# A change to a kernel

A Trainium2 kernel in raw Bass. Each change is traced through the code before it is run; then its result is given, and at the end why.

## The inputs

From the reference program:

~~~python
kernel_name = 'mk_macaron_d2_jaxref_r8_5f0de3'
~~~

The reference program's inputs, by name, type and shape:

~~~text
L0_attn_tokens: float32 [4, 512, 128]
L0_attn_norm_w: float32 [128]
L0_attn_Wq: float32 [128, 1024]
L0_attn_Wkv: float32 [128, 2048]
L0_attn_Wout: float32 [1024, 128]
L0_attn_Wg: float32 [128, 16]
L0_ffn_W1: float32 [512, 128]
L0_ffn_b1: float32 [512]
L0_ffn_W2: float32 [128, 512]
L0_ffn_b2: float32 [128]
L1_attn_ln_gamma: float32 [128]
L1_attn_ln_beta: float32 [128]
L1_attn_w_qkv: float32 [3072, 128]
L1_attn_w_out: float32 [128, 1024]
L1_attn_b_out: float32 [128]
L1_ffn_Wg: float32 [128, 8]
L1_ffn_bg: float32 [8]
L1_ffn_W1: float32 [8, 128, 512]
L1_ffn_W2: float32 [8, 512, 128]
L1_ffn_W3: float32 [8, 128, 512]
~~~

## The kernel

This version passes the check below. Parts that the changes do not touch are left out, as marked.

~~~python
import math
from contextlib import ExitStack
import concourse.bass as bass
from concourse import mybir
from concourse.bass import ds
F32 = mybir.dt.float32
F16 = mybir.dt.float16
BF16 = mybir.dt.bfloat16
I32 = mybir.dt.int32
U32 = mybir.dt.uint32
ALU = mybir.AluOpType
ACT = mybir.ActivationFunctionType
AX = mybir.AxisListType
PHASES = ("ffn", "attn0", "ffn", "moe", "attn1", "moe")
def macaron_block(nc: bass.Bass, ins, out, phases):
# ... lines 16 to 21 left out
    CH = 512
    NCH = TOK // CH
# ... lines 24 to 29 left out
    DFF = ins["L0_ffn_W1"].shape[0]
    FB = DFF // P
    EXPERTS, _, H = ins["L1_ffn_W1"].shape
# ... lines 33 to 39 left out
    W_UP = 64.0
    LN_EPS = 1e-5
    RMS_EPS = 2.0 ** -23
    Q_UP = W_UP * DH ** -0.5
# ... lines 44 to 47 left out
    with ctx:
# ... lines 49 to 65 left out
        before = sb("before", [P, P], F16)
# ... lines 67 to 72 left out
        b1t = sb("b1t", [P, FB, P], F16)
# ... lines 74 to 80 left out
        F1 = sb("F1", [P, FB, P], F16)
        F2 = sb("F2", [P, FB, D], F16)
# ... lines 83 to 134 left out
        HH_0 = carve([2, FB, CH], F16)
        HL_0 = carve([2, FB, CH], F16)
        f_in = carve([2, FB, P], F32)
        f_low = carve([2, FB, P], F32)
        used[0] = 0
        HH_1 = carve([FB, CH], F16)
        HL_1 = carve([FB, CH], F16)
# ... lines 142 to 255 left out
        s_ln_lo = sem("ln_lo")
        s_up_ps = sem("up_ps")
        s_h_hi = sem("h_hi")
        s_h_lo = sem("h_lo")
        s_dn_ps = sem("dn_ps")
        s_x_based = sem("x_based")
        s_x_ffn = sem("x_ffn")
# ... lines 263 to 340 left out
        wq0 = ins["L0_attn_Wq"]
        wkv0 = ins["L0_attn_Wkv"]
        wout0 = ins["L0_attn_Wout"].rearrange("(c p) n -> p c n", p=P)
        wqkv1 = ins["L1_attn_w_qkv"].rearrange("(c p) d -> p c d", p=P)
        wout1 = ins["L1_attn_w_out"]
        def staged(i):
            return stage[:, i // 2, (i % 2) * INNER:(i % 2 + 1) * INNER]
        heads = [(wq0, staged(0), WQh[:], WQl[:], Q_UP),
                 (wkv0[:, 0:INNER], staged(1), WKh[:], WKl[:], W_UP),
                 (wkv0[:, INNER:], staged(2), WVh[:], WVl[:], W_UP),
                 (wout0, staged(3).rearrange("p (c n) -> p c n", c=PAIRS), WOh[:], WOl[:], W_UP)]
        experts = []
        for w, h, l in (("L1_ffn_W1", E1h, E1l), ("L1_ffn_W3", E3h, E3l)):
            for e in range(0, EXPERTS, 4):
                experts.append((ins[w][e:e + 4].rearrange("e p h -> p e h"), h[:, e:e + 4, :], l[:, e:e + 4, :]))
        for e in range(0, EXPERTS, 4):
            experts.append((ins["L1_ffn_W2"][e:e + 4].rearrange("e (c p) d -> p e c d", p=P),
                            E2h[:, e:e + 4].rearrange("p e c d -> p e (c d)"),
                            E2l[:, e:e + 4].rearrange("p e c d -> p e (c d)")))
        def quarter(q):
            i, e = q // 4, q % 4
            return stage[:, i % 2, e * H:(e + 1) * H], experts[i][1][:, e], experts[i][2][:, e]
        NORM_ORDER = ((0, 0), (0, 1), (0, 2), (0, 3), (1, 0), (1, 1), (1, 2), (1, 3), (2, 0), (3, 0), (2, 1), (3, 1),
                      (2, 2), (2, 3), (3, 2), (3, 3), (4, 0), (4, 1), (4, 2), (4, 3), (5, 0), (5, 1), (5, 2), (5, 3))
        NORM_NO = {nc_: i + 1 for i, nc_ in enumerate(NORM_ORDER)}
        TP_BANK = {(0, 0): 2, (0, 1): 3, (0, 2): 2, (0, 3): 3, (1, 0): 2, (2, 3): 7, (3, 2): 7, (3, 3): 7, (4, 0): 7,
                   (5, 3): 7}
        NORM_IN_ATTENTION = (1, 4)
# ... lines 369 to 375 stand in the diff
                {5: ("turn", 4, 1), 8: ("turn", 4, 2), 10: ("turn", 4, 3), 13: ("turn", 5, 0), 14: ("route", 1, 0),
                 21: ("turn", 5, 1), 22: ("route", 1, 1), 29: ("turn", 5, 2), 30: ("route", 1, 2)})
        for c in range(3):
            for k in range(FB):
                FILL[0][14 + 8 * c + k + c // 2] = ("up", c, k)
        def fill(a, t):
            return FILL[a].get(t, (None, None, None))
        def fill_read(a, t):
# ... lines 384 to 389 stand in the diff
                return s_x_ffn, NCH * n + c + 1
            if kind == "gate":
                return s_g_exp, c + 1
            return s_r_lg, NCH * n + c + 1
        def tp_bank(n, c):
# ... lines 395 to 401 stand in the diff
        def gate_bank(c):
            return 1
        def route_bank(m, c):
            return 6 if c == NCH - 1 or (m, c) == (0, 2) else 1
        def qv_bank(a, p):
            return 6 if (a, p) == (1, 0) else 0
        def k_bank(a, p):
            return 7 if (a, p) == (1, 0) else 1
        def quarters(t):
            return (t - 2,) if 2 <= t < 26 else ()
        def late_k(a, t):
            p, m, s, v, o = items(t)
# ... lines 414 to 424 stand in the diff
            return tuple(t - lag if 0 <= t - lag < ITEMS else None for lag in LAGS)
        def seq_of(j):
            return j // PAIRS
        def run_items(body, turns):
            for t in turns:
                body(t)
        MAX_UNITS = (((3, 0),), ((2, 0), (0, 3 * P)), ((1, 0),))
        EXP_UNITS = (((0, 0),), ((1, 0), (3, 3 * P)), ((2, 0),))
        UNIT_AT = (0, CH, 2 * CH)
        UNIT_W = (CH, CH, 2 * P)
        KEY_AT = {k: UNIT_AT[u] + at for u, unit in enumerate(EXP_UNITS) for k, at in unit}
        TLAGS = (0, 1, 2, 3)
        OUT_LAG = 8
        def run_tiles(m, stages, carried):
            for t in range(ETILES + TLAGS[-1]):
                for f, lag in zip(stages, TLAGS):
                    if f is not None and 0 <= t - lag < ETILES:
                        f(t - lag, ETILES * m + t - lag)
                carried(m, t)
        def second_weights(i):
            bank = ps[:, 6 + i % 2, :]
            if i < 6:
                h_, l_, up = ((WQh, WQl, Q_UP), (WKh, WKl, W_UP), (WVh, WVl, W_UP))[i // 2]
                c = CH * (i % 2)
                return h_[:, c:c + CH], l_[:, c:c + CH], bank, up
            c = 4 * (i - 6)
            return WOh[:, c:c + 4], WOl[:, c:c + 4], bank.rearrange("p (c n) -> p c n", c=4), W_UP
        block = ctx.enter_context(nc.Block())
        @block.sync
        def _(sp):
# ... lines 455 to 461 left out
            sp.dma_start(f_in[:, 1], ins["L0_ffn_W2"].rearrange("p (c f) -> p c f", c=FB)).then_inc(s_f_in, 16)
# ... lines 463 to 471 left out
            for i, (src, hi, lo) in enumerate(experts):
                if i == 0:
                    sp.wait_ge(s_wa_lo, 2)
                elif i == 1:
# ... lines 476 to 497 left out
            def moe(n, m):
                for c in range(NCH):
                    sp.wait_ge(s_ln_xn, NORM_NO[n, c])
# ... lines 501 to 526 left out
        def _(pool):
# ... lines 528 to 539 left out
            def rstd_of(n, c):
                pool.wait_ge(s_ln_mv, NORM_NO[n, c])
# ... lines 542 to 551 left out
            def base_add(n, c, row):
                pool.wait_ge(s_ln_xn, NORM_NO[n, c])
# ... lines 554 to 634 left out
            def attention(a, turns=range(TURNS)):
                def body(t):
                    p, m, s, v, o = items(t)
                    if s is not None:
                        j = ITEMS * a + s
                        b = s & 1
                        for u in range(3 if s < ITEMS - 1 else 2):
# ... lines 642 to 644 left out
                            elif s == ITEMS - 1:
# ... lines 646 to 713 left out
            moe(0)
            base_add(4, 0, bout[:])
            attention(1)
            moe(1)
        @block.scalar
        def _(act):
            a_ = nc.scalar
            a_.dma_start(X[:, 0:TPC, :], tokens.rearrange("b (t p) d -> p (b t) d", p=P)[:, 0:TPC, :]).then_inc(s_x_in[0], 16)
            for r in (0, 32):
                a_.dma_start(T32[r:r + 1], ins["L0_ffn_b1"].rearrange("(a n) -> a n", a=1)).then_inc(s_b1_in, 16)
            def normed(n, c):
                act.wait_ge(s_ln_rstd, NORM_NO[n, c])
                for t in range(TPC * c, TPC * (c + 1)):
                    ins_ = a_.activation(XN[:, t, :], X[:, t, :], ACT.Identity, scale=rstd[:, t:t + 1],
                                         bias=shift[:, t:t + 1])
                ins_.then_inc(s_ln_xn, 1)
            def turned_x(n, c):
                act.wait_ge(s_ln_tp, NORM_NO[n, c])
                o = XTh[:, c * CH:(c + 1) * CH]
                bank = ps[:, tp_bank(n, c), :]
                if n == 1:
                    ins_ = a_.activation(o, bank, ACT.Copy, scale=normw[:])
                elif n == 4:
                    ins_ = a_.activation(o, bank, ACT.Identity, scale=gamma[:], bias=beta[:])
                else:
                    ins_ = a_.activation(o, bank, ACT.Copy)
                ins_.then_inc(s_ln_hi, 1)
# ... lines 741 to 749 stand in the diff
                act.wait_ge(s_f_tp, k + 1)
                a_.activation((F1, F2)[k][:].rearrange("p a b -> p (a b)"), ps[:, 1 + 3 * k, :], ACT.Copy
                              ).then_inc(s_f_got, 1)
            def gate_exp(c):
                act.wait_ge(s_g_ps, c + 1)
                a_.activation(gates[:, TPC * c:TPC * (c + 1), :].rearrange("p a b -> p (a b)"),
                              ps[:, gate_bank(c), 0:TPC * HEADS], ACT.Exp, scale=-1.0 / W_UP).then_inc(s_g_exp, 1)
            def head_high(i):
                _, src, hi, _, up = heads[i]
                act.wait_ge(s_wa_in[i], 16)
                ins_ = a_.activation(hi, src, ACT.Copy, scale=up)
                if i < 2:
                    ins_.then_inc(s_wa_hi, 1)
                else:
                    a_.activation(src, src, ACT.Copy, scale=up).then_inc(s_e_up, 1)
            def quarter_high(q):
                src, hi, _ = quarter(q)
                act.wait_ge(s_e_in[q // 4 % 2], 16 * (q // 8 + 1))
                a_.activation(hi, src, ACT.Copy, scale=W_UP)
                a_.activation(src, src, ACT.Copy, scale=W_UP).then_inc(s_e_up, 1)
            b1r = b1t[:].rearrange("p a b -> p (a b)")
            act.wait_ge(s_b1_set, 1)
            act.wait_ge(s_b1_in, 32)
            for r in (0, 32):
                ins_ = a_.activation(b1r[r:r + 1], T32[r:r + 1], ACT.Copy, scale=W_UP)
            ins_.then_inc(s_b1_set, 1)
            normed(0, 0)
            turned_x(0, 0)
# ... lines 778 to 791 stand in the diff
                    ternary(1)
                if c < 2:
                    normed(0, c + 2)
                if c == 1:
                    head_high(0)
                if c == 2:
                    normed(1, 0)
                    head_high(1)
            act.wait_ge(s_wa_in[4], 32)
            a_.activation(WGh[:], wg_in[:, 0:HEADS], ACT.Copy, scale=W_UP).then_inc(s_wa_hi, 1)
            a_.activation(RGh[:], wg_in[:, HEADS:HEADS + EXPERTS], ACT.Copy, scale=W_UP).then_inc(s_wa_hi, 1)
            def chosen_exp(m, h):
                w = PARTS * m + h
                act.wait_ge(s_r_exp, 2 * w + 1)
                a_.activation(wts[:, 1, :], wts[:, 0, :], ACT.Tanh, scale=0.5).then_inc(s_r_exp, 1)
            def attention(a, turns=range(TURNS)):
                base = a * ITEMS
                act.wait_ge(s_att_set, 1)
                def body(t):
                    p, m, s, v, o = items(t)
                    def exps(u):
                        j = base + s
                        act.wait_ge(s_st_ps, 3 * j + u + 1)
                        if s >= 1:
                            act.wait_ge(s_pl, 3 * (j - 1) - a + u + 1)
                        a_.activation(P32[:, :, UNIT_AT[u]:UNIT_AT[u] + UNIT_W[u]], ps[:, 4:6, 0:UNIT_W[u]], ACT.Exp,
                                      bias=lift[:]).then_inc(s_ex_p, 1)
                    def p_high():
# ... lines 820 to 850 left out
                        a_.activation(VH[:, p % RING, :, :, 0:DH],
                                      ps[:, qv_bank(a, p), :].rearrange("p (a b c) -> p a b c", a=TPB, b=2), ACT.Copy,
                                      scale=1.0 / W_UP).then_inc(s_v_hi, 1)
                    def minus_max():
                        j = base + m
                        act.wait_ge(s_nm_ps, j + 1)
                        if m >= 2:
                            act.wait_ge(s_st_ps, 3 * (j - 2) + 3)
                        a_.activation(NM[:, m & 1], ps[:, 2, :], ACT.Copy, scale=-1.0).then_inc(s_nm_sb, 1)
                    kind, n, c = fill(a, t)[:3]
                    last = s == ITEMS - 1
                    if s is not None:
                        exps(0)
                    if last:
                        p_high()
                    if p is not None:
                        q_high()
                        if not late_k(a, t):
                            k_high()
                    if o is not None:
                        turned_high()
                    if s is not None:
                        exps(1)
                        if late_k(a, t):
                            k_high()
                        if last:
                            p_high_last(1)
                        else:
# ... lines 879 to 886 stand in the diff
                        exps(2)
                    if last:
                        p_high_last(2)
                    if m is not None:
                        minus_max()
                    if p is not None:
                        v_high()
                    if t - 1 in STATS[a]:
                        normed(*STATS[a][t - 1])
                    if a == 0 and t == 0:
                        head_high(3)
                    if a == 0:
                        for q in quarters(t):
                            quarter_high(q)
                    if t == TURNS - 3:
                        chosen_exp(a, 0)
                run_items(body, turns)
            def carried(m, t):
                if m == 0:
                    if t == 0:
                        normed(2, 3)
                    if t == 2:
                        turned_x(2, 3)
                    if t in (3, 4):
                        hidden_high(1, 3, 2 * t - 6)
                        hidden_high(1, 3, 2 * t - 5)
                    if t == 5:
                        normed(3, 2)
                    if t == 6:
                        turned_x(3, 2)
                    if t == 8:
                        normed(3, 3)
                    if t == 9:
                        turned_x(3, 3)
# ... lines 921 to 926 left out
                    if t == 42:
                        turned_x(4, 0)
                    if t == 44:
                        attention(1, range(1))
                else:
                    if t == 0:
                        normed(5, 3)
                    if t == 1:
                        turned_x(5, 3)
                    if t == 4:
                        chosen_exp(1, 1)
            def second_high(i):
                act.wait_ge(s_w_tp, i + 1)
                hi, lo, src, up = second_weights(i)
                a_.activation(hi, src, ACT.Copy, scale=up).then_inc(s_w_hi, 1)
            def moe(m):
# ... lines 943 to 948 left out
                def gate(t, w):
# ... lines 950 to 967 left out
                run_tiles(m, (token_high, gate, product_high, result), carried)
# ... lines 969 to 984 left out
        def _(dve):
            v_ = nc.vector
            step = stepper(dve, s_dve_step)
            def stats(n, c):
                if n == 0:
                    dve.wait_ge(s_x_in[c], 16)
                elif n in (1, 3):
                    dve.wait_ge(s_x_ffn, NCH * (n // 2) + c + 1)
                elif n == 4:
# ... lines 994 to 1002 left out
            def turned_x(n, c):
                dve.wait_ge(s_ln_hi, NORM_NO[n, c])
                h = XTh[:, c * CH:(c + 1) * CH]
                l = XTl[:, c * CH:(c + 1) * CH]
                src = ps[:, tp_bank(n, c), :]
                if n == 1:
                    ins_ = v_.scalar_tensor_tensor(l, src, normw[:], h, ALU.mult, ALU.subtract)
                elif n == 4:
                    step(v_.tensor_scalar(T32[:], src, gamma[:], beta[:], ALU.mult, ALU.add))
                    ins_ = v_.tensor_tensor(l, T32[:], h, ALU.subtract)
                else:
                    ins_ = v_.tensor_tensor(l, src, h, ALU.subtract)
                ins_.then_inc(s_ln_lo, 1)
            def hidden_low(f, c, k):
                u, hi, lo = hidden(f, c, k)
                dve.wait_ge(s_h_hi, u + 1)
                v_.scalar_tensor_tensor(lo, ps[:, up_bank(f, c, k), :], 0.0, hi, ALU.max, ALU.subtract
                                        ).then_inc(s_h_lo, 1)
            def x_ffn(f, c):
                dve.wait_ge(s_dn_ps, NCH * f + c + 1)
                dve.wait_ge(s_x_based, NCH * f + c + 1)
                xs = X[:, TPC * c:TPC * (c + 1), :]
                v_.scalar_tensor_tensor(xs, ps[:, dn_bank(f, c), :].rearrange("p (t d) -> p t d", t=TPC), 0.5, xs,
                                        ALU.mult, ALU.add).then_inc(s_x_ffn, 1)
            def head_low(i):
                _, src, hi, lo, up = heads[i]
                dve.wait_ge(s_wa_hi, i + 1)
                v_.scalar_tensor_tensor(lo, src, up, hi, ALU.mult, ALU.subtract).then_inc(s_wa_lo, 1)
# ... lines 1031 to 1040 left out
                dve.wait_ge(s_r_lg, NCH * m + c + 1)
                step(v_.tensor_tensor(lg, lg, bgate[:].unsqueeze(1).broadcast_to([P, TPC, EXPERTS]), ALU.add))
                for t in range(TPC * c, TPC * (c + 1)):
                    ins_ = v_.max(top8[:, t, :], logits[:, t, :])
                step(ins_)
                for t in range(TPC * c, TPC * (c + 1)):
                    ins_ = v_.max_index(idx8[:, t, :], top8[:, t, :], logits[:, t, :])
                step(ins_)
            def ternary(k):
                step(v_.tensor_scalar(f_low[:, k], f_in[:, k], fsm[:, k, 3:4], None, ALU.is_lt))
                v_.scalar_tensor_tensor(f_in[:, k], f_in[:, k], fsm[:, k, 2:3], f_low[:, k], ALU.is_gt, ALU.subtract
                                        ).then_inc(s_f_tern, 1)
            stats(0, 0)
            dve.wait_ge(s_f_in, 32)
            for k in range(2):
                v_.tensor_reduce(fsm[:, k, 0:1], f_in[:, k], AX.XY, ALU.add, apply_absolute_value=True
                                 ).then_inc(s_f_abs, 1)
            stats(0, 1)
            dve.wait_ge(s_f_sum, 1)
            step(v_.tensor_scalar(fsm[:, :, 1], ps[:, 0, 0:2], 1.0 / (DFF * D), 1e-5, ALU.mult, ALU.add))
            v_.tensor_scalar(fsm[:, :, 2], fsm[:, :, 1], 0.5, None, ALU.mult)
            step(v_.tensor_scalar(fsm[:, :, 3], fsm[:, :, 1], -0.5, None, ALU.mult))
            ternary(0)
            b1r = b1t[:].rearrange("p a b -> p (a b)")
            dve.wait_ge(s_b1_set, 2)
            v_.scalar_tensor_tensor(b1r[32:33], T32[32:33], W_UP, b1r[32:33], ALU.mult, ALU.subtract).then_inc(s_b1_set, 1)
            turned_x(0, 0)
            stats(0, 2)
# ... lines 1069 to 1082 stand in the diff
                    head_low(0)
                if c == 2:
                    head_low(1)
            def gate_low():
                dve.wait_ge(s_wa_hi, 4)
                v_.scalar_tensor_tensor(WGl[:], wg_in[:, 0:HEADS], W_UP, WGh[:], ALU.mult, ALU.subtract).then_inc(s_wa_lo, 1)
                v_.scalar_tensor_tensor(RGl[:], wg_in[:, HEADS:HEADS + EXPERTS], W_UP, RGh[:], ALU.mult, ALU.subtract
                                        ).then_inc(s_wa_lo, 1)
            def x_moe(m, c):
                xs = X[:, TPC * c:TPC * (c + 1), :]
                dve.wait_ge(s_y_got[c], 16 * TOPK * (m + 1))
                for j in range(TOPK):
                    if j == 0:
                        dve.wait_ge(s_x_half, NCH * m + c + 1)
                    else:
                        dve.wait_ge(s_x_moe, TOPK * (NCH * m + c) + j)
                    v_.tensor_tensor(xs, xs, Yt[:, c, j], ALU.add).then_inc(s_x_moe, 1)
            def attention(a, turns=range(TURNS)):
                base = a * ITEMS
                fb = 2 * ITEMS * a
                dve.wait_ge(s_att_set, 1)
                def body(t):
                    p, m, s, v, o = items(t)
                    def maxima(u):
                        j = base + m
                        dve.wait_ge(s_mx_ps, 3 * j + u + 1)
                        if u == 0 and m >= 1:
                            dve.wait_ge(s_nm_ps, j)
# ... lines 1111 to 1177 left out
                    kind, n, c = fill(a, t)[:3]
                    if m is not None:
                        maxima(0)
                    if p is not None:
                        q_low()
                        if not late_k(a, t):
                            k_low()
                    if m is not None:
                        maxima(1)
                    if t == TURNS - 1:
                        index_half(a, 0)
                        weight_sets(a, 0)
                    if t == TURNS - 3:
                        counts_half(a, 0)
                    if o is not None:
                        turned_low()
                    if t == TURNS - 3:
                        ranks_half(a, 0)
                    if t == TURNS - 3:
                        rows_half(a, 0, 1)
                        places_half(a, 0, 1)
                    if t == TURNS - 2:
                        rows_half(a, 0, 0)
                        places_half(a, 0, 0)
                    if t == TURNS - 1:
                        tiles_half(a, 0)
                    if m is not None:
                        maxima(2)
                    if late_k(a, t):
# ... lines 1207 to 1214 stand in the diff
                        gate_one(c)
                    if kind == "route":
                        route(n, c)
                    if t == TURNS - 4:
                        chosen_half(a, 0)
                        hot_half(a, 0)
                    if v is not None:
                        evacuate()
                    if s == ITEMS - 1:
                        p_low_last()
                    if p is not None:
                        v_low()
                    if o is not None:
                        add_out()
                    if a == 0 and t == 0:
                        gate_low()
                    if t in STATS[a]:
                        stats(*STATS[a][t])
                    if t == TURNS - 3:
                        spread_half(a, 0)
                    if t == TURNS - 2:
                        weights_half(a, 0)
                    if t == TURNS - 1:
                        homes_half(a, 0)
                        stats(2 + 3 * a, 3)
                run_items(body, turns)
            def spread_half(m, h):
# ... lines 1242 to 1365 left out
            def second_low(i):
                dve.wait_ge(s_w_hi, i + 1)
                hi, lo, src, up = second_weights(i)
                v_.scalar_tensor_tensor(lo, src, up, hi, ALU.mult, ALU.subtract).then_inc(s_w_lo, 1)
            def x_halved(n, m, c):
                xs = X[:, TPC * c:TPC * (c + 1), :]
                dve.wait_ge(s_ln_xn, NORM_NO[n, c])
                v_.scalar_tensor_tensor(xs, XN[:, TPC * c:TPC * (c + 1), :], 0.5, xs, ALU.mult, ALU.add
                                        ).then_inc(s_x_half, 1)
            def carried(m, t):
                if m == 0:
                    if t == 1:
                        x_ffn(1, 2)
                    if t == 2:
                        turned_x(2, 3)
                        stats(3, 2)
                    if t in (3, 4):
                        hidden_low(1, 3, 2 * t - 6)
                        hidden_low(1, 3, 2 * t - 5)
                    if t == 5:
                        x_ffn(1, 3)
                    if t == 6:
                        stats(3, 3)
                        turned_x(3, 2)
                    if t == 7:
                        route(0, 2)
                    if t == 9:
                        turned_x(3, 3)
# ... lines 1394 to 1404 left out
                    if t == 42:
                        turned_x(4, 0)
                    if t == 44:
                        attention(1, range(1))
                else:
                    if t == 1:
                        turned_x(5, 3)
# ... lines 1412 to 1440 left out
            attention(1, range(1, TURNS))
            moe(1)
            for c in range(HCH, NCH):
                xs = X[:, TPC * c:TPC * (c + 1), :]
                dve.wait_ge(s_x_half, NCH + c + 1)
                for j in range(TOPK):
                    dve.wait_ge(s_y_end[c - HCH][j], 16)
                    if j > 0:
                        dve.wait_ge(s_x_moe, TOPK * (NCH + c) + j)
                    v_.tensor_tensor(xs, xs, Yt[:, c, j], ALU.add).then_inc(s_x_moe, 1)
        @block.tensor
        def _(pe):
            mm = nc.tensor.matmul
            def turned_x(n, c):
                pe.wait_ge(s_ln_xn, NORM_NO[n, c])
                for i in range(TPC):
                    ins_ = nc.tensor.transpose(ps[:, tp_bank(n, c), i * P:(i + 1) * P], XN[:, TPC * c + i, :], ident[:])
                ins_.then_inc(s_ln_tp, 1)
            def split_mm(dst, sh, sl, mh, ml, inc=None):
                mm(dst, sh, mh, start=True, stop=False)
                mm(dst, sh, ml, start=False, stop=False)
                ins_ = mm(dst, sl, mh, start=False, stop=True)
                if inc is not None:
                    ins_.then_inc(inc, 1)
                return ins_
            def up(f, c, k):
                u, bank = NCH * FB * f + FB * c + k, up_bank(f, c, k)
# ... lines 1468 to 1475 stand in the diff
                   unit[:].unsqueeze(1).broadcast_to([P, TPC, P]), start=True, stop=False)
                mm(ps[:, bank, :], F1[:, k, :], XTh[:, c * CH:(c + 1) * CH], start=False, stop=False)
                mm(ps[:, bank, :], F1[:, k, :], XTl[:, c * CH:(c + 1) * CH], start=False, stop=True).then_inc(s_up_ps, 1)
            def down(f, c):
                pe.wait_ge(s_h_lo, NCH * FB * f + FB * (c + 1))
                if f == 0 and c >= 2:
                    pe.wait_ge(s_x_ffn, c - 1)
                hi, lo = halves(f, c)
                for i in range(TPC):
                    for k in range(FB):
                        for part in (hi, lo):
                            ins_ = mm(ps[:, dn_bank(f, c), i * D:(i + 1) * D], part[:, k, i * P:(i + 1) * P],
                                      F2[:, k, :], start=(k == 0 and part is hi), stop=(k == FB - 1 and part is lo))
                ins_.then_inc(s_dn_ps, 1)
            def gate(c):
                pe.wait_ge(s_ln_lo, NORM_NO[1, c])
                if c == 0:
                    pe.wait_ge(s_wa_lo, 4)
                for i in range(TPC):
                    tok = slice((TPC * c + i) * P, (TPC * c + i + 1) * P)
                    split_mm(ps[:, gate_bank(c), i * HEADS:(i + 1) * HEADS], XTh[:, tok], XTl[:, tok], WGh[:], WGl[:],
                             s_g_ps if i == TPC - 1 else None)
            def route(m, c):
                pe.wait_ge(s_ln_lo, NORM_NO[3 + 2 * m, c])
                for t in range(TPC * c, TPC * (c + 1)):
                    tok = slice(t * P, (t + 1) * P)
                    split_mm(ps[:, route_bank(m, c), t * EXPERTS:(t + 1) * EXPERTS], XTh[:, tok], XTl[:, tok], RGh[:],
                             RGl[:], s_r_ps if t == TPC * c + TPC - 1 else None)
            pe.wait_ge(s_const_pool, 1)
            pe.wait_ge(s_f_abs, 2)
            for k in range(2):
                ins_ = mm(ps[:, 0, k:k + 1], ones32[:], fsm[:, k, 0:1], start=True, stop=True)
            ins_.then_inc(s_f_sum, 1)
            def ternary(k):
                pe.wait_ge(s_f_tern, k + 1)
                for c in range(FB):
                    ins_ = nc.tensor.transpose(ps[:, 1 + 3 * k, c * P:(c + 1) * P], f_in[:, k, c, :], ident[:])
                ins_.then_inc(s_f_tp, 1)
            turned_x(0, 0)
            ternary(0)
# ... lines 1516 to 1529 stand in the diff
                    ternary(1)
                if c == 1:
                    pe.wait_ge(s_f_got, 2)
                if c >= 1:
                    down(0, c - 1)
            pe.wait_ge(s_wa_lo, 2)
            def attention(a, turns=range(TURNS)):
                base = a * ITEMS
                pe.wait_ge(s_att_set, 1)
                def body(t):
                    p, m, s, v, o = items(t)
                    def project_q():
                        j = base + p
                        if p == 0 and a == 1:
                            pe.wait_ge(s_w_lo, 8)
                        if p % PAIRS == 0:
                            pe.wait_ge(s_ln_lo, NORM_NO[NORM_IN_ATTENTION[a], seq_of(p)])
                        if p >= 1:
                            pe.wait_ge(s_v_lo, j)
                        hp = slice((p % PAIRS) * P, (p % PAIRS + 1) * P)
                        seq = slice(seq_of(p) * SEQ, (seq_of(p) + 1) * SEQ)
                        split_mm(ps[:, qv_bank(a, p), :], WQh[:, hp], WQl[:, hp], XTh[:, seq], XTl[:, seq], s_q_ps)
                    def project_k():
                        if p > LAGS[-1]:
                            pe.wait_ge(s_x_att, base + p - LAGS[-1])
                        elif fill(a, t - 1)[0]:
                            pe.wait_ge(*fill_read(a, t - 1))
                        hp = slice((p % PAIRS) * P, (p % PAIRS + 1) * P)
                        seq = slice(seq_of(p) * SEQ, (seq_of(p) + 1) * SEQ)
                        split_mm(ps[:, k_bank(a, p), :], WKh[:, hp], WKl[:, hp], XTh[:, seq], XTl[:, seq], s_k_ps)
                    def project_v():
                        pe.wait_ge(s_q_lo, base + p + 1)
                        if p == 0 and a == 0:
                            pe.wait_ge(s_lo_pool, 1)
                        hp = slice((p % PAIRS) * P, (p % PAIRS + 1) * P)
                        for i in range(TPB):
                            k = seq_of(p) * SEQ + i * P
                            tok = slice(k, k + P)
                            split_mm(ps[:, qv_bank(a, p), i * P:(i + 1) * P], XTh[:, tok], XTl[:, tok], WVh[:, hp], WVl[:, hp],
                                     s_v_ps if i == TPB - 1 else None)
                    def filled():
                        kind, n, c = fill(a, t)
                        if kind is None:
# ... lines 1573 to 1584 stand in the diff
                            gate(c)
                        else:
                            route(n, c)
                    def maxima(u):
                        j, r = base + m, m % RING
                        if u == 0:
                            if m == 0 and a == 0:
                                pe.wait_ge(s_h_lo, NCH * FB)
                            pe.wait_ge(s_q_hi, j + 1)
                            pe.wait_ge(s_k_hi, j + 1)
                            if m >= 1:
                                pe.wait_ge(s_nm_sb, j)
                        else:
                            pe.wait_ge(s_mx_red, 8 * j + MX_DONE[u])
                        for n_, (i, at) in enumerate(MAX_UNITS[u]):
                            for x in range(2):
                                rows = slice(x * DH, (x + 1) * DH)
                                ins_ = mm(ps[:, 2 + x, at:at + (i + 1) * P], QKh[rows, r, 0, i * P:(i + 1) * P],
                                          QKh[rows, r, 1, 0:(i + 1) * P], start=(n_ == 0),
                                          stop=(n_ == len(MAX_UNITS[u]) - 1))
                        ins_.then_inc(s_mx_ps, 1)
                    def max_rows():
                        pe.wait_ge(s_mx_red, 8 * (base + m) + 8)
                        if m == 0:
                            pe.wait_ge(s_mx_set, 3)
                        for i in range(TPB):
                            ins_ = mm(ps[:, 2, i * P:(i + 1) * P], MX[:, i].rearrange("p x d -> p (x d)"), identh[:],
                                      start=True, stop=True)
                        ins_.then_inc(s_nm_ps, 1)
                    def scores(u):
                        j, r = base + s, s % RING
                        if u == 0:
                            pe.wait_ge(s_nm_sb, j + 1)
                            if a == 1 and s == 0:
                                pe.wait_ge(s_y_sb, ETILES)
                            pe.wait_ge(s_q_lo, j + 1)
                            pe.wait_ge(s_k_lo, j + 1)
                        if u or s >= 1:
                            pe.wait_ge(s_ex_p, 3 * j + u)
                        if a == 0 and s == 0 and u == 0:
                            pe.wait_ge(s_tri_set, 1)
                            pe.wait_ge(s_x_ffn, NCH - 1)
# ... lines 1627 to 1648 left out
                    def outputs(x):
# ... lines 1650 to 1656 left out
                        elif v >= 1:
# ... lines 1658 to 1675 left out
                    def project_out():
# ... lines 1677 to 1681 left out
                        elif p is not None:
# ... lines 1683 to 1773 left out
            def carried(m, t):
                if m == 0:
                    if t == 1:
                        down(1, 2)
                    if t == 2:
                        turned_x(2, 3)
                    if t == 3:
                        pe.wait_ge(s_x_ffn, NCH + 3)
                    if t in (3, 4):
                        up(1, 3, 2 * t - 6)
                        up(1, 3, 2 * t - 5)
                    if t == 5:
                        down(1, 3)
                    if t == 6:
                        turned_x(3, 2)
                    if t == 7:
                        pe.wait_ge(s_x_ffn, 2 * NCH)
                        route(0, 2)
                    if t == 9:
                        turned_x(3, 3)
# ... lines 1794 to 1802 left out
                    if t == 42:
                        pe.wait_ge(s_w_lo, 8)
                        turned_x(4, 0)
                    if t == 44:
                        attention(1, range(1))
                else:
                    if t == 1:
                        turned_x(5, 3)
# ... lines 1811 to 1813 left out
            def moe(m):
# ... lines 1815 to 1828 left out
                def up(t, w):
                    k, e = t % 2, offsets[t]
                    pe.wait_ge(s_t_lo, w + 1)
                    if t >= 1:
                        pe.wait_ge(s_a_sb, w)
                    split_mm(ps[:, 1, :], XTt[:, k, 0], XTt[:, k, 1], E1h[:].rearrange("p e h -> p (e h)")[:, ds(e, H)],
                             E1l[:].rearrange("p e h -> p (e h)")[:, ds(e, H)], s_a_ps)
                    if t >= 1:
                        pe.wait_ge(s_g32_rdy, w)
                    split_mm(ps[:, 2, :], XTt[:, k, 0], XTt[:, k, 1], E3h[:].rearrange("p e h -> p (e h)")[:, ds(e, H)],
                             E3l[:].rearrange("p e h -> p (e h)")[:, ds(e, H)], s_b_ps)
                    if t % HT % 8 == 5 and t % HT + 3 < HT:
                        load_offsets(t + 3)
                    if t == HT - 1:
                        pe.wait_ge(s_r_tile, PARTS * m + 2)
                        load_offsets(HT)
# ... lines 1845 to 1852 left out
                def down(t, w):
                    g, e = t % GRING, offsets[t]
                    pe.wait_ge(s_g_lo, w + 1)
                    if t >= 1:
                        pe.wait_ge(s_y_sb, w)
                    dst = ps[:, 5, 0:D]
                    for f in range(HB):
                        wh = E2h[:].rearrange("p e c d -> p (e c d)")[:, ds(e + f * D, D)]
                        wl = E2l[:].rearrange("p e c d -> p (e c d)")[:, ds(e + f * D, D)]
                        mm(dst, GH[:, g, f, :], wh, start=(f == 0), stop=False)
                        mm(dst, GH[:, g, f, :], wl, start=False, stop=False)
                        ins_ = mm(dst, GL[:, g, f, :], wh, start=False, stop=(f == HB - 1))
                    ins_.then_inc(s_y_ps, 1)
                run_tiles(m, (turned_token, up, turned_product, down), carried)
# ... lines 1867 to 1870 left out
def kernel(**inputs):
# ... lines 1872 to 1877 left out
    for name, a in inputs.items():
        a = _np.ascontiguousarray(a)
        arrays[f"in_{name}"] = a
        args[name] = nc.dram_tensor(f"in_{name}", a.shape, _mybir.dt.from_np(a.dtype), kind="ExternalInput").ap()
    shape = inputs["L0_attn_tokens"].shape
    out = nc.dram_tensor("out_x", shape, _mybir.dt.float32, kind="ExternalOutput").ap()
    macaron_block(nc, args, out, PHASES)
    return _run(nc, [arrays], core_ids=[0]).results[0]["out_x"]
~~~

## The check

Each version is built for the chip and then run in the instruction-level simulator with its race detector on. The run must end, and the outputs must be finite and agree with the reference within bounds. A version can fail by a data race, a semaphore race, a deadlock, NaN or inf, wrong values, a read of memory that it has not written, or a refusal by the build. The simulator fills memory that was never written with NaN and refuses most reads of bytes that still belong to an earlier tile.

## Change 1, to the kernel above

~~~diff
--- before.py
+++ after.py
@@ -369,7 +369,7 @@
         RANK_BANK, SUM_BANK, WEIGHT_BANK = (0, 6), (3, 7), (2, 6)
         STATS = ({3: (1, 1), 6: (1, 2), 8: (1, 3), 11: (2, 0), 18: (3, 0), 19: (2, 1), 26: (3, 1), 27: (2, 2)},
                  {3: (4, 1), 6: (4, 2), 8: (4, 3), 11: (5, 0), 19: (5, 1), 27: (5, 2)})
-        FILL = ({1: ("down", 0, 3), 2: ("gate", 0, 0), 5: ("turn", 1, 1), 6: ("gate", 0, 1), 8: ("turn", 1, 2), 9: ("gate", 0, 2),
+        FILL = ({0: ("up0", 3, 0), 1: ("up0", 3, 1), 3: ("up0", 3, 2), 4: ("up0", 3, 3), 7: ("down", 0, 3), 2: ("gate", 0, 0), 5: ("turn", 1, 1), 6: ("gate", 0, 1), 8: ("turn", 1, 2), 9: ("gate", 0, 2),
                  10: ("turn", 1, 3), 11: ("gate", 0, 3), 13: ("turn", 2, 0), 18: ("down", 1, 0), 20: ("turn", 3, 0),
                  21: ("turn", 2, 1), 26: ("down", 1, 1), 27: ("route", 0, 0), 28: ("turn", 3, 1), 29: ("route", 0, 1),
                  30: ("turn", 2, 2)},
@@ -384,6 +384,8 @@
             kind, n, c = fill(a, t)
             if kind == "turn":
                 return s_ln_lo, NORM_NO[n, c]
+            if kind == "up0":
+                return s_h_lo, FB * n + c + 1
             if kind == "up":
                 return s_h_lo, NCH * FB + FB * n + c + 1
             if kind == "down":
@@ -395,7 +397,7 @@
             return TP_BANK.get((n, c), 1)
         def up_bank(f, c, k):
             if f == 0:
-                return (6, 7, 3, 5)[k] if c == NCH - 1 else (6, 7, 0, 1)[k]
+                return 1 if c == NCH - 1 else (6, 7, 0, 1)[k]
             return 6 + k % 2 if c == NCH - 1 else 1
         def dn_bank(f, c):
             return (4, 5, 4, 1)[c] if f == 0 else (6 if c >= 2 else 1)
@@ -414,11 +416,11 @@
             return p is not None and s is not None and not fill(a, t)[0]
         def hidden(f, c, k):
             u = NCH * FB * f + FB * c + k
-            if f == 0:
+            if f == 0 and c < NCH - 1:
                 return u, HH_0[:, c % 2, k, :], HL_0[:, c % 2, k, :]
             return u, HH_1[:, k, :], HL_1[:, k, :]
         def halves(f, c):
-            return (HH_0[:, c % 2], HL_0[:, c % 2]) if f == 0 else (HH_1, HL_1)
+            return (HH_0[:, c % 2], HL_0[:, c % 2]) if f == 0 and c < NCH - 1 else (HH_1, HL_1)
         LAGS = (0, 1, 2, 3, 4)
         TURNS = ITEMS + LAGS[-1]
         def items(t):
@@ -741,9 +743,9 @@
             def hidden_high(f, c, k):
                 u, hi, _ = hidden(f, c, k)
                 act.wait_ge(s_up_ps, u + 1)
-                if f == 0 and c >= 2:
+                if f == 0 and c == 2:
                     act.wait_ge(s_dn_ps, c - 1)
-                if f == 1 and c >= 1:
+                if f == 1:
                     act.wait_ge(s_dn_ps, NCH + c)
                 a_.activation(hi, ps[:, up_bank(f, c, k), :], ACT.Relu).then_inc(s_h_hi, 1)
             def ternary(k):
@@ -778,14 +780,14 @@
             ternary(0)
             normed(0, 1)
             for c in range(NCH):
-                hidden_high(0, c, 0)
-                hidden_high(0, c, 1)
-                if c < NCH - 1:
-                    turned_x(0, c + 1)
-                else:
+                if c == NCH - 1:
                     act.wait_ge(s_small_in, 16 * 6)
                     turned_x(1, 0)
                     head_high(2)
+                    break
+                hidden_high(0, c, 0)
+                hidden_high(0, c, 1)
+                turned_x(0, c + 1)
                 hidden_high(0, c, 2)
                 hidden_high(0, c, 3)
                 if c == 0:
@@ -879,8 +881,8 @@
                             p_high()
                     if kind == "turn":
                         turned_x(n, c)
-                    if kind == "up":
-                        hidden_high(1, n, c)
+                    if kind in ("up", "up0"):
+                        hidden_high(int(kind == "up"), n, c)
                     if kind == "gate":
                         gate_exp(c)
                     if s is not None:
@@ -1069,14 +1071,16 @@
             ternary(1)
             stats(0, 3)
             for c in range(NCH):
+                if c == NCH - 1:
+                    turned_x(1, 0)
+                    x_ffn(0, c - 1)
+                    break
                 hidden_low(0, c, 0)
                 hidden_low(0, c, 1)
-                turned_x(*((0, c + 1) if c < NCH - 1 else (1, 0)))
-                if c == NCH - 1:
-                    x_ffn(0, c - 1)
+                turned_x(0, c + 1)
                 hidden_low(0, c, 2)
                 hidden_low(0, c, 3)
-                if 1 <= c < NCH - 1:
+                if c >= 1:
                     x_ffn(0, c - 1)
                 if c == 1:
                     stats(1, 0)
@@ -1207,8 +1211,8 @@
                         k_low()
                     if kind == "turn":
                         turned_x(n, c)
-                    if kind == "up":
-                        hidden_low(1, n, c)
+                    if kind in ("up", "up0"):
+                        hidden_low(int(kind == "up"), n, c)
                     if kind == "down":
                         x_ffn(n, c)
                     if kind == "gate":
@@ -1468,8 +1472,6 @@
                 pe.wait_ge(s_ln_lo, NORM_NO[2 * f, c])
                 if f == 0 and u >= 4:
                     pe.wait_ge(s_h_lo, u - 3)
-                if f == 0 and c == NCH - 1 and k == 3:
-                    pe.wait_ge(s_x_ffn, 2)
                 if f == 1 and c == NCH - 1 and k >= 2:
                     pe.wait_ge(s_h_lo, u - 1)
                 mm(ps[:, bank, :].rearrange("p (a b) -> p a b", a=TPC), b1t[:, k, :],
@@ -1516,14 +1518,16 @@
             pe.wait_ge(s_b1_set, 3)
             pe.wait_ge(s_f_got, 1)
             for c in range(NCH):
+                if c == NCH - 1:
+                    pe.wait_ge(s_ln_lo, NORM_NO[0, c - 1])
+                    turned_x(1, 0)
+                    down(0, c - 1)
+                    break
                 up(0, c, 0)
                 up(0, c, 1)
                 if c >= 1:
                     pe.wait_ge(s_ln_lo, NORM_NO[0, c - 1])
-                if c < NCH - 1:
-                    turned_x(0, c + 1)
-                else:
-                    turned_x(1, 0)
+                turned_x(0, c + 1)
                 up(0, c, 2)
                 up(0, c, 3)
                 if c == 0:
@@ -1573,12 +1577,12 @@
                             return
                         if p is None:
                             pe.wait_ge(s_x_att, base + o)
-                        elif t > 0:
+                        else:
                             pe.wait_ge(s_k_lo, base + p + 1)
                         if kind == "turn":
                             turned_x(n, c)
-                        elif kind == "up":
-                            up(1, n, c)
+                        elif kind in ("up", "up0"):
+                            up(int(kind == "up"), n, c)
                         elif kind == "down":
                             down(n, c)
                         elif kind == "gate":
~~~

### Trace

1. The diff, in order.
 - FILL[0]: `up0` (3,0), (3,1), (3,2), (3,3) at turns 0, 1, 3, 4; `("down", 0, 3)` moves from turn 1 to 7.
 - `fill_read`: `up0` maps to `s_h_lo`, `FB * n + c + 1`.
 - `up_bank`: f=0, c=3 uses bank 1 for every k, instead of 6, 7, 3, 5.
 - `hidden`, `halves`: chunk 3 of f=0 uses HH_1/HL_1.
 - ACT `hidden_high`: the `s_dn_ps` wait stays for f=0 only at c=2; f=1 waits at every c.
 - ACT, DVE and PE prologues: at c=3 the four hidden units go; `turned_x(1, 0)` and the c=2 remainder stay.
 - ACT and DVE attention bodies: `up0` calls hidden_high / hidden_low with f=0.
 - PE `up`: the `s_x_ffn, 2` wait goes.
 - PE `filled`: the `s_k_lo` wait now holds at turn 0 too.

2. Constants. F1 is filled whole from one bank of 512 fp32 columns through `p a b -> p (a b)` with b=P=128, so FB=4. NORM_ORDER and the four-entry `dn_bank` give NCH=4. LAGS is (0,1,2,3,4), so `items(t)` yields p=t, m=t-1, s=t-2, v=t-3, o=t-4.

3. Bank 1 across turns. Turn 0: project_k writes bank 1 and k_high/k_low read it. The new `else` makes PE wait `s_k_lo >= 1` before up(0,3,0) overwrites it. At turn 1, project_k has p=1, not above 4, and waits `fill_read(0, 0)` = s_h_lo >= 4*3+0+1 = 13, which is hidden_low's increment for u=12. At turn 5, p=5 waits `s_x_att >= 1`; the DVE issues hidden_low before add_out in turn 4, and `s_x_att` is its add_out signal by name. The bank handover closes. For a=1, FILL[1] has no turn 0, so `filled` returns early.

4. Does HH_1 overwrite data still being read? `used[0] = 0` precedes HH_1, of 4*512*2 = 4096 B; HH_0 is 8192 B in the same arena, where its start is not shown. hidden_high(0,3,0) no longer waits on `s_dn_ps`, but waits `s_up_ps >= 13`. That comes from up(0,3,0), issued on PE after down(0,2). The Trainium skill's TensorE page says matmuls start and complete in program order, so down(0,1) and down(0,2) have finished reading. Ordered.

5. Removed wait in `up`. `s_x_ffn, 2` guarded k=3 in bank 5, which was also down(0,1)'s bank. Bank 5 is no longer used by up, so the need vanishes. In the prologue, down(0,2) waits `s_h_lo >= 12` and `s_x_ffn >= 1`; the DVE supplies 12 from c=0..2 and x_ffn(0,0) inside c=1. PE leaves the prologue.

6. Statistics dependence. stats(1,1) at turn 3 needs s_x_ffn 2, and stats(1,2) at turn 6 needs 3; x_ffn(0,2) in the shortened DVE prologue gives 3. stats(1,3) at turn 8 needs 4, given by x_ffn(0,3) at turn 7. XTh chunk 3 is overwritten by turned_x(1,3) at turn 10, after up0 at turn 4. Those orders hold.

7. Who else waits on `s_h_lo`, whose increments now come later? Each printed increment is in hidden_low: one per unit. After the prologue the count is 12 (c=0,1,2 times 4). Turn 0 adds u=12, giving 13. Turn 1 adds u=13, giving 14. Turn 2 holds `gate`, adding none. Turn 3 gives 15 and turn 4 gives 16.
 An unchanged reader stands in PE's maxima: `if u == 0: if m == 0 and a == 0: pe.wait_ge(s_h_lo, NCH * FB)`. That is s_h_lo >= 16, with m=0, hence at turn 1.

8. Can 16 be reached while PE stands at that wait? `run_items` calls body(t) in ascending t, so PE's turn 1 precedes turns 3 and 4 in its single instruction stream. Whether maxima(0) comes before or after `filled` within turn 1 is in the omitted lines, but both orders leave at most 14: units u=14 and u=15 need up(0,3,2) and up(0,3,3), which PE issues at turns 3 and 4. hidden_low(0,3,2) waits `s_h_hi >= 15`; hidden_high(0,3,2) waits `s_up_ps >= 15`; that increment is up(0,3,2)'s own. The cycle is PE maxima -> s_h_lo 16 -> DVE -> ACT -> s_up_ps -> PE.

9. Could the old code meet this wait? Its prologue ran all sixteen hidden_low units before attention, so 16 was reached without turn 3. The diff has no hunk changing the maxima line. Another increment elsewhere is not supported by the arithmetic either: f=1's `u + 1` thresholds start at NCH*FB, so sixteen must be exactly the f=0 total.

10. Anything that would fail before turn 1? New banks are written by TensorE and read by ACT and DVE, all legal. HH_1 and HL_1 have the shape [P, FB, CH] that f=1 already gives to the same calls, so no operand is refused. hidden_high writes HH_1 and hidden_low writes HL_1 before down(0,3) would read them at turn 7. No earlier race stands out in printed lines; omitted carve lines leave a slight uncertainty about other buffers sharing HH_1's bytes.

11. Weighing: the bank 1 reuse and the HH_1 overlap are ordered. The unchanged threshold of 16 in maxima at turn 1 cannot be met on any schedule, because PE itself must issue the missing two units at turns 3 and 4. The forecast is a deadlock, with PE stuck in attention 0 at turn 1 and s_h_lo at no more than 14.

Verdict before the run: it deadlocks (chance of passing: 2 in 100).

### Result

The version deadlocked.

~~~text
DeadlockException: Deadlock detected!
simulate(): machine quiescent with 35 timeline(s) still parked — deadlock:
  core 0 I-1947: parked on SemWait { wait: SyncWait { sync_type: semaphore, id: 150, ant_name: Some("q_ps"), wait_mode: sem_ge_imm, wait_value: Some(2), wait_reg: None }, receive_overhead_ns: 8 }
  core 0 I-265: parked on SemWait { wait: SyncWait { sync_type: semaphore, id: 168, ant_name: Some("ph_act"), wait_mode: sem_ge_imm, wait_value: Some(1), wait_reg: None }, receive_overhead_ns: 35 }
[cut]
~~~

## Trying a fix

Steps 7 and 8 found this fault. The shortened message fits: `q_ps` waits for 2, so PE lacks turn 1's `project_q`, likely behind `maxima(0)`, whose `s_h_lo` threshold `NCH * FB` is 16. Only the twelve prologue units need covering.

~~~diff
--- before.py
+++ after.py
@@ -1594,5 +1594,5 @@
                         if u == 0:
                             if m == 0 and a == 0:
-                                pe.wait_ge(s_h_lo, NCH * FB)
+                                pe.wait_ge(s_h_lo, (NCH - 1) * FB)
                             pe.wait_ge(s_q_hi, j + 1)
                             pe.wait_ge(s_k_hi, j + 1)
~~~

The prologue supplies all 12 increments, so the wait no longer depends on turns 3 and 4. Chunk 3 now reads bank 1, while maxima writes banks 2 and 3; their earlier transposes are covered by `s_ln_lo`. `down` still waits for 16 at turn 7. The remaining risks are an omitted wait that expects `down(0, 3)` earlier and arena bytes shared with `HH_1` or `HL_1`. The printed orders outweigh them. Chance of passing: 77 in 100.

The patched version passed the check.

The pass confirms that a count of 12 lets the run end with every check met; the patched version was not run on a chip. The patch cures the fault and gives up no part of the change. "need covering" is false: `down(0, 2)` already waits for those twelve in the same PE stream, so the new wait adds nothing and could be deleted. The placing of `project_q` behind `maxima(0)` was a guess at left-out lines.

## Why change 1 failed

The rule comes from the code: PE cannot wait for increments that depend on matmuls later in its own stream. Before the change, all 16 units were issued in the prologue, and the wait also kept `maxima` off bank 3, which unit (0, 3, 2) used. A chip would hang too (not run); the Trainium skill's page on debugging hangs names unsatisfiable semaphore waits as a cause.

The trace in hindsight. The forecast was right. Steps 7 and 8 decide the case, and they hold. Step 9 has a slip: f=1's units start at `NCH * FB` = 16, so its first `u + 1` threshold is 17, not 16. Its conclusion, that sixteen is the f=0 total, still holds.

Step 4 did not know where HH_0 starts, and step 10 left other carved buffers in doubt. The patched version keeps the same carving and the same bank 1 reuse, and its pass shows no simulator complaint about them.

To carry over. When work that increments a semaphore is moved later into an engine loop, list every wait on that semaphore, including unchanged ones, and count for each the increments possible before the waiting engine must issue the moved work itself.
